# A change to a kernel

A Trainium2 kernel in raw Bass. Each change is traced through the code before it is run; then its result is given, and at the end why.

## The inputs

From the reference program:

~~~python
kernel_name = 'mk_conv_seq_d4_conv_nhwc768_7300a9'
~~~

The reference program's inputs, by name, type and shape:

~~~text
x: float32 [2, 128, 128, 768]
L0_conv_w1: float32 [2, 8, 96, 96]
L0_conv_b1: float32 [2, 8, 96]
L0_conv_w2: float32 [2, 8, 96, 96]
L0_conv_b2: float32 [2, 8, 96]
L1_conv_w1: float32 [2, 8, 96, 96]
L1_conv_b1: float32 [2, 8, 96]
L1_conv_w2: float32 [2, 8, 96, 96]
L1_conv_b2: float32 [2, 8, 96]
L2_conv_w1: float32 [2, 8, 96, 96]
L2_conv_b1: float32 [2, 8, 96]
L2_conv_w2: float32 [2, 8, 96, 96]
L2_conv_b2: float32 [2, 8, 96]
L3_conv_w1: float32 [2, 8, 96, 96]
L3_conv_b1: float32 [2, 8, 96]
L3_conv_w2: float32 [2, 8, 96, 96]
L3_conv_b2: float32 [2, 8, 96]
~~~

## The kernel

This version passes the check below. Lines that stand in the diff are not repeated here, as marked.

~~~python
from contextlib import ExitStack
import numpy as np
import concourse.bass as bass
from concourse import mybir
F32 = mybir.dt.float32
ALU = mybir.AluOpType
ACT = mybir.ActivationFunctionType
P = 128
H = W = 128
KW = W // 2 + 1
HALF = H // 2
NSUM = HALF + 1
CB = 96
NLAYER = 3
LAMBDA = 0.01
ORTHO = float(H * W) ** 0.5
HARTLEY_GAIN = ORTHO / 2
CONST_SHAPES = [("dft_w", 2 * KW), ("dft_h_re", P), ("dft_h_im", P), ("idft_h", P),
                ("idft_w_sum", P), ("idft_w_diff", P), ("identity", CB),
                ("hartley_scale", 1)]
CONST_COLS = sum(n for _, n in CONST_SHAPES)
NCHUNK = HALF // 4 + 1
LOADS = [(0, 16), (112, 16), (16, 16), (96, 16), (32, 32), (64, 32)]
# ... lines 24 to 38 stand in the diff
    if k == 0:
        return [(0, 4, 0), (H - 3, 3, 4)]
    return [(4 * k, 4, 0), (H - 4 * k - 3, 4, 4)]
STORES_BEFORE = [16 * sum(len(chunk_rows(i)) for i in range(k % RING, k, RING)) for k in range(NCHUNK)]
STORES = [16 * sum(len(chunk_rows(i)) for i in range(r, NCHUNK, RING)) for r in range(RING)]
def constants():
    def cos(a):
        return np.cos(2 * np.pi * (a % 128) / 128)
    def sin(a):
        return np.sin(2 * np.pi * (a % 128) / 128)
    n = np.arange(128)
    k65, k63 = np.arange(65), np.arange(1, 64)
    m = {}
    m["dft_w"] = np.hstack([cos(np.outer(n, POS)), -sin(np.outer(n, POS))])
    c_h = cos(np.outer(k65, n))
    c_h[[0, 64]] *= 0.5
    s_h = sin(np.outer(k63, n))
    m["dft_h_re"] = np.vstack([c_h, s_h])
    m["dft_h_im"] = np.vstack([c_h, -s_h])
    m["idft_h"] = np.hstack([cos(np.outer(n, k65)), sin(np.outer(n, k63))])
    edge = cos(np.outer(POS[:2], n))
    c_w, s_w = 2 * cos(np.outer(k63, n)), 2 * sin(np.outer(k63, n))
    m["idft_w_sum"] = np.vstack([edge, c_w, -s_w]) / (H * W)
    m["idft_w_diff"] = np.vstack([-edge, -s_w, -c_w]) / (H * W)
    m["identity"] = np.eye(P, CB)
    m["hartley_scale"] = np.full((P, 1), 1 / ORTHO)
    return np.ascontiguousarray(np.hstack([m[name] for name, _ in CONST_SHAPES]).astype(np.float32))
def layer_scales():
    out = np.zeros((NLAYER, P, 6), np.float32)
# ... lines 68 to 75 stand in the diff
            return ctx.enter_context(nc.sbuf_tensor(name, shape, F32))
        def sem(name):
            return ctx.enter_context(nc.semaphore(name))
        const = sb("const", [P, CONST_COLS])
        mat, at = {}, 0
        for name, cols in CONST_SHAPES:
            mat[name] = const[:, at:at + cols]
            at += cols
        Xt = sb("X", [P, CB * P])
        X = Xt[:, :].rearrange("p (c s) -> p c s", s=P)
        St = sb("S", [P, KW * 2 * P])
        S = St[0:CB, :].rearrange("c (k t s) -> c k t s", t=2, s=P)
        Sflat = St[0:CB, :]
        V = St[:, 0:P * CB].rearrange("p (h c) -> p h c", c=CB)
        Tt = sb("T", [P, KW * 2 * CB])
# ... lines 91 to 112 stand in the diff
        bank = ctx.enter_context(nc.psum_tensor("bank", [P, 8, 512], F32))
# ... lines 114 to 137 stand in the diff
            return bank[0:CB, 4 + j % 4, :]
        def b_cols(j):
            return slice(4 * j * P, min(4 * j + 4, 2 * KW) * P)
        def t_bank(j):
            return bank[:, j % 4, 0:4 * CB]
        def c_bank(j):
# ... lines 144 to 149 stand in the diff
        def take_turn(copy, j, e):
            copy(ZT[:, :, 4 * j:4 * j + 4].rearrange("p c s -> p s c"),
                 t_bank(j).rearrange("p (s c) -> p s c", c=CB)).then_inc(t_taken[e], 1)
# ... lines 153 to 158 stand in the diff
            def load(g, image, chan):
                h0, n = LOADS[g]
                src = x[bass.ds(image, 1), h0:h0 + n, :, bass.ds(chan, CB)]
                sp.dma_start(landing[:, h0:h0 + n, :],
                             src.rearrange("a h w c -> w (a h) c")).then_inc(rows_loaded[g], 16)
            for g in range(len(LOADS)):
                load(g, 0, 0)
            sp.dma_start(const[:, :], consts).then_inc(const_loaded, 16)
            with sp.Fori(0, n_unit) as u:
                image, chan = sp.snap(u % n_img), sp.snap((u // n_img) * CB)
                following = sp.snap((u + 1) % n_unit)
                image1, chan1 = sp.snap(following % n_img), sp.snap((following // n_img) * CB)
                sp.wait_ge(b_done, u * N_B + N_B)
                for g in range(len(LOADS)):
                    load(g, image1, chan1)
                for k in range(NCHUNK):
                    sp.wait_ge(rows_ready, u * NCHUNK + (k + 2))
                    for h0, n, at in chunk_rows(k):
                        dst = out[bass.ds(image, 1), h0:h0 + n, :, bass.ds(chan, CB)]
                        sp.dma_start(dst.rearrange("a h w c -> w (a h) c"),
                                     rows_out[k % RING][:, at:at + n, :]).then_inc(stored[k % RING], 16)
            for r in range(RING):
# ... lines 181 to 254 stand in the diff
            def forward(u):
                pe.wait_ge(x_ready, (u + 1) * NCHUNK)
                for j in range(N_A):
                    if j >= 4:
                        pe.wait_ge(a_taken, u * N_A + (j - 3))
                    for i in range(3):
                        last = mm(a_bank(j)[:, i * 2 * KW:(i + 1) * 2 * KW], X[:, 3 * j + i, :], mat["dft_w"],
                                  start=True, stop=True)
                    last.then_inc(a_done, 1)
                    if j == 1:
                        pe.wait_ge(rows_ready, u * NCHUNK + 1)
                pe.wait_ge(a_taken, u * N_A + N_A)
                for j in range(N_B):
                    if j >= 4:
                        pe.wait_ge(b_taken[j % 2], u * len(range(j % 2, N_B, 2)) + ((j - 4) // 2 + 1))
                    for q in range(4 * j, min(4 * j + 4, 2 * KW)):
                        i = q - 4 * j
# ... lines 272 to 292 stand in the diff
                        o = t_bank(j)[:, i * CB:(i + 1) * CB]
                        pos, part = (s, 0) if s < KW else (s - KW + 2, 1)
                        last = mm(o, S[:, pos, part, :], mat["identity"][0:CB, :], start=True, stop=s >= 2)
                        if s < 2:
                            last = mm(o, S[:, pos, 1, :], mat["identity"][0:CB, :], start=False, stop=True)
                    last.then_inc(t_done, 1)
                for e in range(2):
                    pe.wait_ge(t_taken[e], (u + 1) * (N_T // 2))
                for j in range(N_C):
                    if j >= 4:
                        pe.wait_ge(c_taken[j % 2], u * (N_C // 2) + ((j - 4) // 2 + 1))
                    for i in range(4):
                        last = mm(c_bank(j)[:, i * P:(i + 1) * P], ZT[:, 4 * j + i, :], mat["idft_h"],
                                  start=True, stop=True)
                    last.then_inc(c_done, 1)
                for e in range(2):
                    pe.wait_ge(c_taken[e], (u + 1) * (N_C // 2))
                for k in range(NCHUNK):
                    if k >= 3:
                        pe.wait_ge(rows_ready, u * NCHUNK + (k - 1))
                    even, odds = d_banks(k)
                    h0, n = 4 * k, min(4, NSUM - 4 * k)
                    s = 1 if n == 1 or k == 0 else 0
                    if n > s:
                        mm(odds[:, s * CB:n * CB], mat["idft_w_diff"], V[:, HALF + h0 + s:HALF + h0 + n, :],
                           start=True, stop=True)
                    mm(even[:, 0:n * CB], mat["idft_w_sum"], V[:, h0:h0 + n, :], start=True,
                       stop=True).then_inc(d_done, 1)
# ... lines 321 to 381 stand in the diff
                    take_turn(copy, j, 0)
                for j in range(0, N_C, 2):
                    act.wait_ge(c_done, u * N_C + (j + 1))
                    take_c(copy, j, 0)
                for k in range(NCHUNK - 1):
                    act.wait_ge(d_done, u * NCHUNK + (k + 1))
                    if k >= 2:
                        act.wait_ge(rows_ready, u * NCHUNK + k)
                    s = 1 if k == 0 else 0
                    copy(odd[k % 2][:, s:4, :], d_banks(k)[1][:, s * CB:4 * CB].rearrange("p (h c) -> p h c", c=CB)).then_inc(odd_ready, 1)
        @block.vector
# ... lines 393 to 414 stand in the diff
                dve.wait_ge(edge_step, e0 + 1)
                for t in range(parts):
                    last = dve.scalar_tensor_tensor(edge[:, t], y[t], lo, edge[:, t], ALU.min, ALU.add)
# ... lines 418 to 458 stand in the diff
                    take_turn(dve.tensor_copy, j, 1)
                for j in range(1, N_C, 2):
                    dve.wait_ge(c_done, u * N_C + (j + 1))
                    take_c(dve.tensor_copy, j, 1)
                for k in range(NCHUNK):
                    if k < NCHUNK - 1:
                        dve.wait_ge(odd_ready, u * (NCHUNK - 1) + (k + 1))
                    else:
                        dve.wait_ge(d_done, u * NCHUNK + NCHUNK)
                    dve.wait_ge(stored[k % RING], u * STORES[k % RING] + (1 + STORES_BEFORE[k]))
                    n = min(4, NSUM - 4 * k)
                    s = 1 if n == 1 or k == 0 else 0
                    even = d_banks(k)[0][:, 0:n * CB].rearrange("p (h c) -> p h c", c=CB)
                    o = rows_out[k % RING]
                    if s:
                        last = dve.tensor_copy(o[:, 0, :], even[:, 0, :])
                    if n > s:
                        dve.tensor_tensor(o[:, s:n, :], even[:, s:n, :], odd[k % 2][:, s:n, :], ALU.add)
                        last = dve.tensor_tensor(o[:, 4:4 + n - s, :][:, ::-1, :], even[:, s:n, :], odd[k % 2][:, s:n, :],
                                                 ALU.subtract)
                    last.then_inc(rows_ready, 1)
def build(nc, arrays, shape):
    ins = {}
# ... lines 482 to 488 stand in the diff
    w1 = np.stack([ws[f"L{n}_conv_w1"] for n in range(NLAYER)])
# ... lines 490 to 503 stand in the diff
        "hb1": c(ws["L3_conv_b1"][0][:, :, None]),
        "consts": constants(),
    }
def kernel(**inputs):
    import concourse.bacc as _bacc
    from concourse.bass_utils import run_bass_kernel_spmd as _run
    ws = {k: np.asarray(v) for k, v in inputs.items() if k != "x"}
    arrays = lay_out(np.asarray(inputs["x"]), ws)
    nc = _bacc.Bacc("TRN2", target_bir_lowering=False, num_devices=1)
    build(nc, arrays, arrays["x"].shape)
    r = _run(nc, [arrays], core_ids=[0])
    return r.results[0]["out"]
~~~

## The check

Each version is built for the chip and then run in the instruction-level simulator with its race detector on. The run must end, and the outputs must be finite and agree with the reference within bounds. A version can fail by a data race, a semaphore race, a deadlock, NaN or inf, wrong values, a read of memory that it has not written, or a refusal by the build. The simulator fills memory that was never written with NaN and refuses most reads of bytes that still belong to an earlier tile. The race detector takes semaphore waits and drains, with what follows from them, as order. Queue order serves between TensorE's matmuls and transposes, except in the row-tile case below; on another engine it does not order a compute instruction's write after an earlier compute instruction's read, whatever the distance. It also counts as data races, when nothing orders them, two engines on one PSUM bank and 32-partition quadrant, reads included; two matmuls from different row tiles of one tiling mode into one bank and quadrant; and two Pool instructions in which different Q7 cores both read or both write the same 16 partitions, the cores being counted from each operand's start partition. A wait on an engine's compute instruction covers its earlier compute instructions. Most reads of SBUF or PSUM bytes last written under another tensor's name are refused, padding included.

## Change 1, to the kernel above

~~~diff
--- before.py
+++ after.py
@@ -24,15 +24,27 @@
 LOAD_OF = [1] * 4 + [3] * 4 + [5] * 9
 N_A = CB // 3
 N_B = -(-2 * KW // 4)
-GROUPS = [(0, 2)] + [(p, min(4, KW - p)) for p in range(2, KW, 4)]
+GROUPS = [(p, min(4, KW - p)) for p in range(2, KW, 4)]
+EDGES = len(GROUPS) // 2
+GROUPS[EDGES:EDGES] = [GROUPS.pop(), (0, 2)]
+EDGES = GROUPS.index((0, 2))
 N_G = len(GROUPS)
+N_COMPLEX = NLAYER * N_G
+N_STEP = (NLAYER + 1) * N_G
 N_T = P // 4
 N_C = CB // 4
 POS = np.array([0, HALF] + list(range(1, HALF)))
-RING = 3
-HIN_RING = 3
+RING = 5
+COMB_RING = 3
 def group_of(position):
-    return max(g for g, (p, n) in enumerate(GROUPS) if p <= position)
+    return next(g for g, (p, n) in enumerate(GROUPS) if p <= position < p + n)
+def product(s, t=0):
+    return 3 * min(s, N_COMPLEX) + max(0, s - N_COMPLEX) + t
+def step_before(s, t):
+    n = product(s, t) - 4
+    return None if n < 0 else next(b for b in range(s, -1, -1) if product(b) <= n)
+def b_groups(position, e):
+    return len(range(e, position // 2 + 1, 2))
 def chunk_rows(k):
     if k == NCHUNK - 1:
         return [(HALF, 1, 0)]
@@ -68,8 +80,9 @@
     for layer in range(NLAYER):
         f, g = (1 / ORTHO, ORTHO) if layer == 0 else (1.0, 1.0)
         out[layer] = [f, -f, g, -g, LAMBDA * g, -LAMBDA * g]
+        out[layer, CB, 3] = g
     return out
-def spectral_layers(nc, x, w1, w2, b1, scales, hw1, hw2, hb1, consts, out, n_img, n_blk):
+def spectral_layers(nc, x, w1, w2, b1, b2, scales, hw1, hw2, hb1, consts, out, n_img, n_blk):
     n_unit = n_img * n_blk
     with ExitStack() as ctx:
         def sb(name, shape):
@@ -91,22 +104,28 @@
         T = Tt[:, :].rearrange("p (k t c) -> p k t c", t=2, c=CB)
         ZT = Tt[:, 0:CB * P].rearrange("p (c s) -> p c s", s=P)
         landing = Tt[:, 0:H * CB].rearrange("p (h c) -> p h c", c=CB)
-        O1 = [sb(f"O1_{i}", [CB + 1, 2, 4 * P]) for i in range(2)]
-        hin = [sb(f"hin{i}", [CB, 4 * P]) for i in range(HIN_RING)]
+        O1 = [sb(f"O1_{i}", [CB + 1, 3, 4 * P]) for i in range(2)]
+        comb = [sb(f"comb{i}", [CB, 4 * P]) for i in range(COMB_RING)]
         edge = sb("edge", [CB, 2, 2, P])
-        odd = [sb(f"odd{i}", [P, 4, CB]) for i in range(2)]
-        rows_out = [sb(f"rows_out{i}", [P, 8, CB]) for i in range(RING)]
+        scratch = sb("scratch", [P, 24 * P])
+        odd = [scratch[:, 4 * i * CB:4 * (i + 1) * CB].rearrange("p (h c) -> p h c", c=CB) for i in range(2)]
+        rows_out = [St[:, (P + 8 * i) * CB:(P + 8 * i + 8) * CB].rearrange("p (h c) -> p h c", c=CB) for i in range(RING)]
+        mix_shared, mlp_shared = [[scratch[0:CB, (2 * m + i) * 4 * P:(2 * m + i + 1) * 4 * P] for i in range(2)]
+                                  for m in range(2)]
+        Y = scratch[0:CB, 16 * P:24 * P].rearrange("c (t k) -> c t k", t=2)
         w1_in = sb("w1_in", [CB, 2, CB])
-        w2_in = sb("w2_in", [CB + 1, 2, CB])
+        w2_in = sb("w2_in", [CB, 2, CB])
         b1_in = sb("b1_in", [CB, 2])
         scale_in = sb("scale_in", [P, 6])
         hw1_in = sb("hw1_in", [CB, CB])
         hw2_in = sb("hw2_in", [CB + 1, CB])
         hb1_in = sb("hb1_in", [CB, 1])
-        M1 = sb("M1", [CB, 2, 2, CB])
-        M2 = sb("M2", [CB + 1, 2, 2, CB])
-        bias1 = sb("bias1", [CB, 2])
-        lam = sb("lam", [P, 2])
+        M1 = [sb(f"M1_{i}", [CB, 3, CB]) for i in range(2)]
+        M2 = [sb(f"M2_{i}", [CB + 1, 3, CB]) for i in range(2)]
+        M1_next = sb("M1_next", [CB, 3, CB])
+        M2_next = sb("M2_next", [CB + 1, 3, CB])
+        bias1 = [sb(f"bias1_{i}", [CB, 2]) for i in range(2)]
+        lam = [sb(f"lam{i}", [P, 2]) for i in range(2)]
         HM1 = sb("HM1", [CB, CB])
         HM2 = sb("HM2", [CB + 1, CB])
         hbias1 = sb("hbias1", [CB, 1])
@@ -114,24 +133,30 @@
         const_loaded = sem("const_loaded")
         rows_loaded = [sem(f"rows_loaded{g}") for g in range(len(LOADS))]
         weights_loaded, hweights_loaded = sem("weights_loaded"), sem("hweights_loaded")
-        w1_ready, w2_ready, hw_ready = sem("w1_ready"), sem("w2_ready"), sem("hw_ready")
+        w_ready, hw_ready = sem("w_ready"), sem("hw_ready")
         ones_set = sem("ones_set")
         x_ready = sem("x_ready")
         a_done, a_lower, a_taken = sem("a_done"), sem("a_lower"), sem("a_taken")
         b_done, b_taken = sem("b_done"), [sem("b_taken_act"), sem("b_taken_dve")]
         t_done, t_taken = sem("t_done"), [sem("t_taken_act"), sem("t_taken_dve")]
         c_done, c_taken = sem("c_done"), [sem("c_taken_act"), sem("c_taken_dve")]
-        hin_ready = sem("hin_ready")
+        comb_ready = sem("comb_ready")
+        mix_shared_done, mix_shared_ready = sem("mix_shared_done"), sem("mix_shared_ready")
+        mlp_shared_done, mlp_shared_ready = sem("mlp_shared_done"), sem("mlp_shared_ready")
+        mix_taken, relu_done, y_ready = sem("mix_taken"), sem("relu_done"), sem("y_ready")
+        next_ready = sem("next_ready")
         mix_done, o1_ready = sem("mix_done"), sem("o1_ready")
         mlp_done, z_upper = sem("mlp_done"), sem("z_upper")
         s_updated = sem("s_updated")
         edge_step = sem("edge_step")
         d_done, odd_ready, rows_ready = sem("d_done"), sem("odd_ready"), sem("rows_ready")
         stored = [sem(f"stored{r}") for r in range(RING)]
-        def mix_banks(i):
-            return [bank[0:CB, 2 * (i % 2) + t, :] for t in range(2)]
-        def mlp_banks(i):
-            return [bank[0:CB, 4 + 2 * (i % 2) + t, :] for t in range(2)]
+        def mix_bank(s, t=0):
+            return bank[0:CB, product(s, t) % 4, 0:GROUPS[s % N_G][1] * P]
+        def mlp_bank(s, t=0):
+            return bank[0:CB, 4 + product(s, t) % 4, 0:GROUPS[s % N_G][1] * P]
+        def columns(s):
+            return slice(0, GROUPS[s % N_G][1] * P)
         def a_bank(j):
             return bank[:, j % 4, 0:3 * 2 * KW]
         def b_bank(j):
@@ -144,6 +169,10 @@
             return bank[:, 4 + j % 4, :]
         def d_banks(k):
             return [bank[:, (4, 6, 2)[k % 3] + t, :] for t in range(2)]
+        def wait_for_stores(eng, u, j):
+            if b_cols(j).stop > P * CB >= b_cols(j - 2 if j > 1 else j).stop:
+                for ring in range(RING):
+                    eng.wait_ge(stored[ring], u * STORES[ring] + 1)
         def take_b(copy, j, b0, e):
             cols = b_cols(j)
             copy(Sflat[:, cols], b_bank(j)[:, 0:cols.stop - cols.start]).then_inc(b_taken[e], 1)
@@ -153,6 +182,23 @@
         def take_c(copy, j, e):
             copy(V[:, :, 4 * j:4 * j + 4].rearrange("p h c -> p c h"),
                  c_bank(j).rearrange("p (c h) -> p c h", h=P)).then_inc(c_taken[e], 1)
+        def fold(eng, k, u, shared=False):
+            if shared or k == LOAD_OF.index(LOAD_OF[k]):
+                for g in (LOAD_OF[k] - 1, LOAD_OF[k]):
+                    eng.wait_ge(rows_loaded[g], (u + 1) * 16)
+            h0, n = 4 * k, min(4, NSUM - 4 * k)
+            if n == 1 or k == 0:
+                a = landing[:, h0, :]
+                ins = eng.tensor_tensor(X[:, :, h0], a, a, ALU.add)
+                if n == 1:
+                    ins.then_inc(x_ready, 1)
+                    return
+                h0, n = 1, 3
+            a = landing[:, h0:h0 + n, :]
+            b = landing[:, H - h0 - n + 1:H - h0 + 1, :][:, ::-1, :]
+            eng.tensor_tensor(X[:, :, h0:h0 + n].rearrange("p c s -> p s c"), a, b, ALU.add)
+            eng.tensor_tensor(X[:, :, HALF + h0:HALF + h0 + n].rearrange("p c s -> p s c"), a, b,
+                               ALU.subtract).then_inc(x_ready, 1)
         block = ctx.enter_context(nc.Block())
         @block.sync
         def _(sp):
@@ -181,74 +227,84 @@
                 sp.wait_ge(stored[r], 1 + n_unit * STORES[r])
         @block.gpsimd
         def _(pool):
-            def fold(k, u):
-                if k == LOAD_OF.index(LOAD_OF[k]):
-                    for g in (LOAD_OF[k] - 1, LOAD_OF[k]):
-                        pool.wait_ge(rows_loaded[g], (u + 1) * 16)
-                h0, n = 4 * k, min(4, NSUM - 4 * k)
-                if n == 1 or k == 0:
-                    a = landing[:, h0, :]
-                    ins = pool.tensor_tensor(X[:, :, h0], a, a, ALU.add)
-                    if n == 1:
-                        ins.then_inc(x_ready, 1)
-                        return
-                    h0, n = 1, 3
-                a = landing[:, h0:h0 + n, :]
-                b = landing[:, H - h0 - n + 1:H - h0 + 1, :][:, ::-1, :]
-                pool.tensor_tensor(X[:, :, h0:h0 + n].rearrange("p c s -> p s c"), a, b, ALU.add)
-                pool.tensor_tensor(X[:, :, HALF + h0:HALF + h0 + n].rearrange("p c s -> p s c"), a, b,
-                                   ALU.subtract).then_inc(x_ready, 1)
-            for k in range(NCHUNK):
-                fold(k, 0)
+            for k in range(0, NCHUNK, 2):
+                fold(pool, k, 0, shared=True)
+            def combine(u, s):
+                p0, n = GROUPS[s % N_G]
+                if s < N_G:
+                    for e in range(2):
+                        pool.wait_ge(b_taken[e], u * len(range(e, N_B, 2)) + b_groups(p0 + n - 1, e))
+                else:
+                    pool.wait_ge(s_updated, u * N_STEP + (s - N_G + 2))
+                if s >= COMB_RING:
+                    pool.wait_ge(mix_done, u * N_STEP + (s - COMB_RING + 1))
+                pool.tensor_tensor(comb[s % COMB_RING][:, 0:n * P].rearrange("c (k s) -> c k s", s=P),
+                                   S[:, p0:p0 + n, 0, :], S[:, p0:p0 + n, 1, :],
+                                   ALU.add if s < N_COMPLEX else ALU.subtract).then_inc(comb_ready, 1)
+            def load_weights(index, layer):
+                pool.dma_start(w1_in[:, :, :], w1[bass.ds(index, 1)].rearrange("a c t o -> c (a t) o")).then_inc(weights_loaded, 16)
+                pool.dma_start(w2_in[:, :, :], w2[bass.ds(index, 1)].rearrange("a c t o -> c (a t) o")).then_inc(weights_loaded, 16)
+                pool.dma_start(M2_next[CB:CB + 1, 1:3, :], b2[bass.ds(index, 1)]).then_inc(weights_loaded, 16)
+                pool.dma_start(b1_in[:, :], b1[bass.ds(index, 1)].rearrange("a c t -> c (a t)")).then_inc(weights_loaded, 16)
+                pool.dma_start(scale_in[:, :], scales[layer]).then_inc(weights_loaded, 16)
+            def prepare_weights(u, layer):
+                it = u * NLAYER + layer
+                pool.wait_ge(weights_loaded, (it + 1) * 80)
+                for nxt, w in ((M1_next, w1_in), (M2_next, w2_in)):
+                    pool.tensor_tensor(nxt[0:CB, 1, :], w[0:CB, 1, :], w[0:CB, 0, :], ALU.subtract)
+                    pool.tensor_scalar(nxt[0:CB, 0, :], w[0:CB, 0, :], 1.0, None, ALU.mult)
+                    last = pool.tensor_tensor(nxt[0:CB, 2, :], w[0:CB, 0, :], w[0:CB, 1, :], ALU.add)
+                last.then_inc(next_ready, 1)
+                pool.wait_ge(next_ready, it + 1)
+                b = layer % 2
+                if layer:
+                    pool.wait_ge(s_updated, u * N_STEP + (layer - 1) * N_G + 1)
+                scale_weights(M1[b], M1_next, 0)
+                scale_weights(M2[b], M2_next, 2)
+                pool.tensor_copy(bias1[b][:, :], b1_in[:, :])
+                pool.tensor_copy(lam[b][:, :], scale_in[:, 4:6]).then_inc(w_ready, 1)
+                pool.wait_ge(w_ready, it + 1)
+            def scale_weights(m, nxt, column):
+                rows = m.shape[0]
+                pool.tensor_tensor(m[:, 0:2, :].rearrange("c t o -> c (t o)"), nxt[:, 0:2, :].rearrange("c t o -> c (t o)"),
+                                   scale_in[0:rows, column:column + 1].to_broadcast([rows, 2 * CB]), ALU.mult)
+                return pool.tensor_tensor(m[:, 2, :], nxt[:, 2, :],
+                                          scale_in[0:rows, column + 1:column + 2].to_broadcast([rows, CB]), ALU.mult)
             pool.wait_ge(const_loaded, 16)
+            pool.wait_ge(ones_set, 3)
             with pool.Fori(0, n_unit) as u:
                 block_of = pool.snap(u // n_img)
-                for layer in range(NLAYER):
-                    it = u * NLAYER + layer
-                    g0 = (u * (NLAYER + 1) + layer) * N_G
-                    index = pool.snap(layer * n_blk + block_of)
-                    pool.dma_start(w1_in[:, :, :], w1[bass.ds(index, 1)].rearrange("a c t o -> c (a t) o")).then_inc(weights_loaded, 16)
-                    pool.dma_start(w2_in[:, :, :], w2[bass.ds(index, 1)].rearrange("a c t o -> c (a t) o")).then_inc(weights_loaded, 16)
-                    pool.dma_start(b1_in[:, :], b1[bass.ds(index, 1)].rearrange("a c t -> c (a t)")).then_inc(weights_loaded, 16)
-                    pool.dma_start(scale_in[:, :], scales[layer]).then_inc(weights_loaded, 16)
-                    pool.wait_ge(weights_loaded, (it + 1) * 64)
-                    if layer:
-                        pool.wait_ge(mix_done, g0)
-                    f, nf, g, ng = (scale_in[:, n:n + 1] for n in range(4))
-                    pool.tensor_tensor(M1[:, 0, :, :].rearrange("c t o -> c (t o)"), w1_in[:, :, :].rearrange("c t o -> c (t o)"),
-                                       f[0:CB].to_broadcast([CB, 2 * CB]), ALU.mult)
-                    pool.tensor_scalar(M1[:, 1, 0, :], w1_in[:, 1, :], nf[0:CB], None, ALU.mult)
-                    pool.tensor_scalar(M1[:, 1, 1, :], w1_in[:, 0, :], f[0:CB], None, ALU.mult).then_inc(w1_ready, 1)
-                    if layer:
-                        pool.wait_ge(s_updated, g0 + 1)
-                    pool.tensor_tensor(M2[:, 0, :, :].rearrange("c t o -> c (t o)"), w2_in[:, :, :].rearrange("c t o -> c (t o)"),
-                                       g[0:CB + 1].to_broadcast([CB + 1, 2 * CB]), ALU.mult)
-                    pool.tensor_copy(bias1[:, :], b1_in[:, :])
-                    pool.tensor_copy(lam[:, :], scale_in[:, 4:6])
-                    pool.tensor_scalar(M2[0:CB, 1, 0, :], w2_in[0:CB, 1, :], ng[0:CB], None, ALU.mult)
-                    pool.tensor_scalar(M2[0:CB, 1, 1, :], w2_in[0:CB, 0, :], g[0:CB], None, ALU.mult).then_inc(w2_ready, 1)
-                    if layer == 0:
-                        pool.wait_ge(a_done, u * N_A + N_A)
-                    for k in range(layer * NCHUNK // NLAYER, (layer + 1) * NCHUNK // NLAYER):
-                        fold(k, u + 1)
-                    pool.wait_ge(w2_ready, it + 1)
-                pool.dma_start(hw1_in[:, :], hw1[bass.ds(block_of, 1)].rearrange("a c o -> c (a o)")).then_inc(hweights_loaded, 16)
-                pool.dma_start(hw2_in[:, :], hw2[bass.ds(block_of, 1)].rearrange("a c o -> c (a o)")).then_inc(hweights_loaded, 16)
-                pool.dma_start(hb1_in[:, :], hb1[bass.ds(block_of, 1)].rearrange("a c o -> c (a o)")).then_inc(hweights_loaded, 16)
-                pool.wait_ge(hweights_loaded, (u + 1) * 48)
-                pool.tensor_tensor(HM1[:, :], hw1_in[:, :], mat["hartley_scale"][0:CB].to_broadcast([CB, CB]), ALU.mult)
-                pool.tensor_copy(hbias1[:, :], hb1_in[:, :])
-                pool.tensor_scalar(HM2[:, :], hw2_in[:, :], HARTLEY_GAIN, None, ALU.mult).then_inc(hw_ready, 1)
-                g0 = (u * (NLAYER + 1) + NLAYER) * N_G
-                for i, (p0, n) in enumerate(GROUPS):
-                    pool.wait_ge(s_updated, g0 + (i + 2 - N_G))
-                    if i >= HIN_RING:
-                        pool.wait_ge(mix_done, g0 + (i + 1 - HIN_RING))
-                    pool.tensor_tensor(hin[i % HIN_RING][:, 0:n * P].rearrange("c (k s) -> c k s", s=P),
-                                       S[:, p0:p0 + n, 0, :], S[:, p0:p0 + n, 1, :],
-                                       ALU.subtract).then_inc(hin_ready, 1)
+                load_weights(pool.snap(block_of), 0)
+                prepare_weights(u, 0)
+                for ahead in range(2):
+                    combine(u, ahead)
+                for s in range(N_COMPLEX):
+                    layer, i = divmod(s, N_G)
+                    pool.wait_ge(relu_done, u * N_COMPLEX + (s + 1))
+                    o = O1[s % 2]
+                    pool.tensor_tensor(o[0:CB, 2, columns(s)], o[0:CB, 0, columns(s)], o[0:CB, 1, columns(s)],
+                                       ALU.add).then_inc(o1_ready, 1)
+                    combine(u, s + 2)
+                    k = s - N_G
+                    if 0 <= k < NCHUNK:
+                        fold(pool, k, u + 1)
+                    if i == 0 and layer + 1 < NLAYER:
+                        load_weights(pool.snap((layer + 1) * n_blk + block_of), layer + 1)
+                    if i == 0 and layer + 1 == NLAYER:
+                        pool.dma_start(hw1_in[:, :], hw1[bass.ds(block_of, 1)].rearrange("a c o -> c (a o)")).then_inc(hweights_loaded, 16)
+                        pool.dma_start(hw2_in[:, :], hw2[bass.ds(block_of, 1)].rearrange("a c o -> c (a o)")).then_inc(hweights_loaded, 16)
+                        pool.dma_start(hb1_in[:, :], hb1[bass.ds(block_of, 1)].rearrange("a c o -> c (a o)")).then_inc(hweights_loaded, 16)
+                    if i == EDGES and layer + 1 < NLAYER:
+                        prepare_weights(u, layer + 1)
+                    if i == EDGES and layer + 1 == NLAYER:
+                        pool.wait_ge(hweights_loaded, (u + 1) * 48)
+                        pool.tensor_tensor(HM1[:, :], hw1_in[:, :], mat["hartley_scale"][0:CB].to_broadcast([CB, CB]), ALU.mult)
+                        pool.tensor_copy(hbias1[:, :], hb1_in[:, :])
+                        pool.tensor_scalar(HM2[:, :], hw2_in[:, :], HARTLEY_GAIN, None, ALU.mult).then_inc(hw_ready, 1)
+                for s in range(N_COMPLEX + 2, N_STEP):
+                    combine(u, s)
                 pool.wait_ge(hw_ready, u + 1)
-                pool.wait_ge(mlp_done, g0 + N_G)
+                pool.wait_ge(mlp_done, u * N_STEP + N_STEP)
         @block.tensor
         def _(pe):
             mm = pe.matmul
@@ -272,21 +328,57 @@
                         last = mm(b_bank(j)[:, i * P:(i + 1) * P], T[:, q // 2, q % 2, :],
                                   mat[("dft_h_re", "dft_h_im")[q % 2]], start=True, stop=True)
                     last.then_inc(b_done, 1)
-            def layer_groups(g0, mix, mlp, before_mlp):
-                for i in range(N_G + 1):
-                    if i < N_G:
-                        mix(i, *GROUPS[i]).then_inc(mix_done, 1)
-                    if i >= 1:
-                        j = i - 1
-                        if j == 0:
-                            before_mlp()
-                        pe.wait_ge(o1_ready, g0 + (j + 1))
-                        pe.wait_ge(s_updated, g0 + (1 if j < 2 else j))
-                        mlp(j, *GROUPS[j]).then_inc(mlp_done, 1)
-            def inverse(u, s0):
+            def wait_for_bank(u, s, t, waited, complex_taken, taken, taken_base):
+                b = step_before(s, t)
+                if b is None or b in waited:
+                    return
+                waited.add(b)
+                if b < N_COMPLEX:
+                    pe.wait_ge(complex_taken, u * N_COMPLEX + (b + 1))
+                else:
+                    pe.wait_ge(taken, u * N_STEP + (b + 1 + taken_base))
+            def layers(u):
+                mix_waited, mlp_waited = set(), set()
+                for s in range(N_STEP + 1):
+                    if s < N_STEP:
+                        b = s // N_G % 2
+                        if s % N_G == 0:
+                            if s < N_COMPLEX:
+                                pe.wait_ge(w_ready, u * NLAYER + (s // N_G + 1))
+                            else:
+                                pe.wait_ge(hw_ready, u + 1)
+                        pe.wait_ge(comb_ready, u * N_STEP + (s + 1))
+                        v = comb[s % COMB_RING][:, columns(s)]
+                        wait_for_bank(u, s, 0, mix_waited, mix_taken, o1_ready, 0)
+                        if s < N_COMPLEX:
+                            p0, n = GROUPS[s % N_G]
+                            mm(mix_bank(s), M1[b][:, 0, :], v, start=True, stop=True).then_inc(mix_shared_done, 1)
+                            for t in (1, 2):
+                                wait_for_bank(u, s, t, mix_waited, mix_taken, o1_ready, 0)
+                                last = mm(mix_bank(s, t).rearrange("c (k s) -> c k s", s=P), M1[b][:, t, :],
+                                          S[:, p0:p0 + n, t - 1, :], start=True, stop=True)
+                        else:
+                            last = mm(mix_bank(s), HM1[:, :], v, start=True, stop=True)
+                        last.then_inc(mix_done, 1)
+                    if s >= 1:
+                        j = s - 1
+                        b = j // N_G % 2
+                        o1 = O1[j % 2]
+                        pe.wait_ge(o1_ready, u * N_STEP + (j + 1))
+                        wait_for_bank(u, j, 0, mlp_waited, y_ready, s_updated, 1)
+                        if j < N_COMPLEX:
+                            mm(mlp_bank(j), M2[b][0:CB, 0, :], o1[0:CB, 2, columns(j)], start=True,
+                               stop=True).then_inc(mlp_shared_done, 1)
+                            for t in (1, 2):
+                                wait_for_bank(u, j, t, mlp_waited, y_ready, s_updated, 1)
+                                last = mm(mlp_bank(j, t), M2[b][:, t, :], o1[:, t - 1, columns(j)], start=True, stop=True)
+                        else:
+                            last = mm(mlp_bank(j), HM2[:, :], o1[:, 0, columns(j)], start=True, stop=True)
+                        last.then_inc(mlp_done, 1)
+            def inverse(u):
                 for j in range(N_T):
                     slots = range(4 * j, 4 * j + 4)
-                    pe.wait_ge(s_updated, s0 + (2 + max(group_of(s if s < KW else s - KW + 2) for s in slots)))
+                    pe.wait_ge(s_updated, u * N_STEP + (N_COMPLEX + 2 + max(group_of(s if s < KW else s - KW + 2) for s in slots)))
                     if j >= 4:
                         pe.wait_ge(t_taken[j % 2], u * (N_T // 2) + ((j - 4) // 2 + 1))
                     for i, s in enumerate(slots):
@@ -321,61 +413,51 @@
             pe.wait_ge(const_loaded, 16)
             with pe.Fori(0, n_unit) as u:
                 forward(u)
-                with pe.Fori(0, NLAYER) as layer:
-                    it = pe.snap(u * NLAYER + layer + 1)
-                    g0 = pe.snap((u * (NLAYER + 1) + layer) * N_G)
-                    for e in range(2):
-                        pe.wait_ge(b_taken[e], (u + 1) * len(range(e, N_B, 2)))
-                    pe.wait_ge(w1_ready, it)
-                    def mix(i, p0, n):
-                        for t in range(2):
-                            o = mix_banks(i)[t][:, 0:n * P].rearrange("c (k s) -> c k s", s=P)
-                            for part in range(2):
-                                last = mm(o, M1[:, part, t, :], S[:, p0:p0 + n, part, :], start=part == 0, stop=part == 1)
-                        return last
-                    def mlp(i, p0, n):
-                        for t in range(2):
-                            o = mlp_banks(i)[t][:, 0:n * P]
-                            mm(o, M2[:, 0, t, :], O1[i % 2][:, 0, 0:n * P], start=True, stop=False)
-                            last = mm(o, M2[0:CB, 1, t, :], O1[i % 2][0:CB, 1, 0:n * P], start=False, stop=True)
-                        return last
-                    layer_groups(g0, mix, mlp, lambda: pe.wait_ge(w2_ready, it))
-                g0 = pe.snap((u * (NLAYER + 1) + NLAYER) * N_G)
-                pe.wait_ge(hw_ready, u + 1)
-                def hmix(i, p0, n):
-                    pe.wait_ge(hin_ready, u * N_G + (i + 1))
-                    return mm(mix_banks(i)[0][:, 0:n * P], HM1[:, :], hin[i % HIN_RING][:, 0:n * P],
-                              start=True, stop=True)
-                def hmlp(i, p0, n):
-                    return mm(mlp_banks(i)[0][:, 0:n * P], HM2[:, :], O1[i % 2][:, 0, 0:n * P], start=True, stop=True)
-                layer_groups(g0, hmix, hmlp, lambda: None)
-                inverse(u, g0)
+                layers(u)
+                inverse(u)
         @block.scalar
         def _(act):
             def copy(o, i):
                 return act.activation(o, i, ACT.Copy)
-            def relu_groups(g0, parts, bias):
-                for i, (p0, n) in enumerate(GROUPS):
-                    act.wait_ge(mix_done, g0 + (i + 1))
-                    if i >= 2:
-                        act.wait_ge(mlp_done, g0 + (i - 1))
-                    for t in range(parts):
-                        last = act.activation(O1[i % 2][0:CB, t, 0:n * P], mix_banks(i)[t][:, 0:n * P], ACT.Relu,
-                                              bias=bias[:, t:t + 1])
-                    last.then_inc(o1_ready, 1)
+            def layers(u):
+                for s in range(N_COMPLEX + 1):
+                    c = u * N_COMPLEX + s
+                    if s < N_COMPLEX:
+                        act.wait_ge(mix_shared_done, c + 1)
+                        if s >= 2:
+                            act.wait_ge(mix_taken, c - 1)
+                        copy(mix_shared[s % 2][:, columns(s)], mix_bank(s)).then_inc(mix_shared_ready, 1)
+                    if s >= 1:
+                        j = s - 1
+                        act.wait_ge(mlp_shared_done, c)
+                        if j >= 2:
+                            act.wait_ge(y_ready, c - 2)
+                        copy(mlp_shared[j % 2][:, columns(j)], mlp_bank(j)).then_inc(mlp_shared_ready, 1)
+                    if s < N_COMPLEX:
+                        b = s // N_G % 2
+                        if s % N_G == 0:
+                            act.wait_ge(w_ready, u * NLAYER + (s // N_G + 1))
+                        act.wait_ge(mix_taken, c + 1)
+                        for t in range(2):
+                            o = O1[s % 2][0:CB, t, columns(s)]
+                            last = act.activation(o, o, ACT.Relu, bias=bias1[b][:, t:t + 1])
+                        last.then_inc(relu_done, 1)
+                act.wait_ge(hw_ready, u + 1)
+                for s in range(N_COMPLEX, N_STEP):
+                    act.wait_ge(mix_done, u * N_STEP + (s + 1))
+                    act.wait_ge(mlp_done, u * N_STEP + (s - 1))
+                    act.activation(O1[s % 2][0:CB, 0, columns(s)], mix_bank(s), ACT.Relu,
+                                   bias=hbias1[:, 0:1]).then_inc(o1_ready, 1)
             with act.Fori(0, n_unit) as u:
                 for j in range(N_A):
                     act.wait_ge(a_lower, u * N_A + (j + 1))
                     copy(T[0:NSUM, :, :, 3 * j:3 * j + 3].rearrange("p k t c -> p c t k"),
                          a_bank(j)[0:NSUM].rearrange("p (c t k) -> p c t k", t=2, k=KW)).then_inc(a_taken, 1)
                 for j in range(0, N_B, 2):
+                    wait_for_stores(act, u, j)
                     act.wait_ge(b_done, u * N_B + (j + 1))
                     take_b(copy, j, None, 0)
-                with act.Fori(0, NLAYER) as layer:
-                    act.wait_ge(w2_ready, u * NLAYER + layer + 1)
-                    relu_groups(act.snap((u * (NLAYER + 1) + layer) * N_G), 2, bias1)
-                act.wait_ge(hw_ready, u + 1)
-                relu_groups(act.snap((u * (NLAYER + 1) + NLAYER) * N_G), 1, hbias1)
+                layers(u)
                 act.wait_ge(x_ready, (u + 2) * NCHUNK)
                 for j in range(0, N_T, 2):
                     act.wait_ge(t_done, u * N_T + (j + 1))
@@ -393,22 +475,25 @@
         def _(dve):
             for i in range(2):
                 dve.memset(O1[i][CB:CB + 1, :, :], 1.0).then_inc(ones_set, 1)
-            dve.wait_ge(ones_set, 2)
+            dve.memset(M2_next[CB:CB + 1, 0, :], 0.0).then_inc(ones_set, 1)
+            dve.wait_ge(ones_set, 3)
             dve.memset(edge[:, 0, :, :], 0.0).then_inc(s_updated, 1)
             dve.memset(edge[:, 1, :, :], 0.0).then_inc(rows_ready, 1)
             for r in range(RING):
                 dve.memset(rows_out[r][:, :, :], 0.0).then_inc(stored[r], 1)
-            def add_shrunk(i, g0, p0, n, parts, hi, lo):
+            def add_shrunk(u, s, y, hi, lo):
+                p0, n = GROUPS[s % N_G]
                 for op, limit, signal in ((ALU.max, hi, z_upper), (ALU.min, lo, s_updated)):
-                    for t in range(parts):
-                        s = S[:, p0:p0 + n, t, :]
-                        last = dve.scalar_tensor_tensor(s, mlp_banks(i)[t][:, 0:n * P].rearrange("c (k s) -> c k s", s=P),
-                                                        limit, s, op, ALU.add)
+                    for t, part in enumerate(y):
+                        v = S[:, p0:p0 + n, t, :]
+                        last = dve.scalar_tensor_tensor(v, part.rearrange("c (k s) -> c k s", s=P), limit, v, op, ALU.add)
                     last.then_inc(signal, 1)
                     if signal is z_upper:
-                        dve.wait_ge(z_upper, g0 + (i + 1))
-            def add_edges(g0, e0, parts, hi, lo, factor):
-                y = [mlp_banks(0)[t][:, 0:2 * P].rearrange("c (k s) -> c k s", s=P) for t in range(parts)]
+                        dve.wait_ge(z_upper, u * N_STEP + (s + 1))
+            def add_edges(u, s, y, hi, lo, factor):
+                parts = len(y)
+                y = [part.rearrange("c (k s) -> c k s", s=P) for part in y]
+                e0 = u * (3 * (NLAYER + 1)) + 3 * (s // N_G)
                 for t in range(parts):
                     last = dve.tensor_scalar(edge[:, t], y[t], hi, None, ALU.max)
                 last.then_inc(edge_step, 1)
@@ -418,41 +503,66 @@
                 last.then_inc(edge_step, 1)
                 dve.wait_ge(edge_step, e0 + 2)
                 for t in range(parts):
-                    s = S[:, 0:2, t, :]
-                    last = dve.scalar_tensor_tensor(s, edge[:, t], factor, s, ALU.mult, ALU.add)
+                    v = S[:, 0:2, t, :]
+                    last = dve.scalar_tensor_tensor(v, edge[:, t], factor, v, ALU.mult, ALU.add)
                 last.then_inc(edge_step, 1)
                 dve.wait_ge(edge_step, e0 + 3)
                 for t in range(parts):
                     f = factor if t == 0 else -factor
-                    s = S[:, 0:2, t, :]
-                    dve.scalar_tensor_tensor(s[:, :, 0:1], edge[:, t, :, 0:1], f, s[:, :, 0:1], ALU.mult, ALU.add)
-                    last = dve.scalar_tensor_tensor(s[:, :, 1:P], edge[:, t, :, 1:P][:, :, ::-1], f, s[:, :, 1:P],
+                    v = S[:, 0:2, t, :]
+                    dve.scalar_tensor_tensor(v[:, :, 0:1], edge[:, t, :, 0:1], f, v[:, :, 0:1], ALU.mult, ALU.add)
+                    last = dve.scalar_tensor_tensor(v[:, :, 1:P], edge[:, t, :, 1:P][:, :, ::-1], f, v[:, :, 1:P],
                                                     ALU.mult, ALU.add)
                 last.then_inc(z_upper, 1)
-                dve.wait_ge(z_upper, g0 + 1)
+                dve.wait_ge(z_upper, u * N_STEP + (s + 1))
                 dve.memset(edge[:, 0, 0, 0:1], 0.0).then_inc(s_updated, 1)
-            def update_groups(g0, e0, parts, hi, lo, factor):
-                for i, (p0, n) in enumerate(GROUPS):
-                    dve.wait_ge(mlp_done, g0 + (i + 1))
-                    if i == 0:
-                        add_edges(g0, e0, parts, hi, lo, factor)
+            def layers(u):
+                for s in range(N_STEP + 1):
+                    c, g = u * N_COMPLEX + s, u * N_STEP + s
+                    if s < N_COMPLEX:
+                        dve.wait_ge(mix_shared_ready, c + 1)
+                        if s >= 2:
+                            dve.wait_ge(mlp_done, g - 1)
+                        dve.wait_ge(mix_done, g + 1)
+                        for t, own in ((1, 1), (0, 2)):
+                            last = dve.tensor_tensor(O1[s % 2][0:CB, t, columns(s)], mix_bank(s, own),
+                                                     mix_shared[s % 2][:, columns(s)], ALU.add)
+                        last.then_inc(mix_taken, 1)
+                    if s == 0:
+                        continue
+                    j = s - 1
+                    add = add_edges if j % N_G == EDGES else add_shrunk
+                    if j < N_COMPLEX:
+                        dve.wait_ge(mlp_shared_ready, c)
+                        dve.wait_ge(mlp_done, g)
+                        if j >= 1:
+                            dve.wait_ge(s_updated, g)
+                        for t, own in ((1, 1), (0, 2)):
+                            last = dve.tensor_tensor(Y[:, t, columns(j)], mlp_bank(j, own),
+                                                     mlp_shared[j % 2][:, columns(j)], ALU.add)
+                        last.then_inc(y_ready, 1)
+                        if j % N_G == 0:
+                            dve.wait_ge(w_ready, u * NLAYER + (j // N_G + 1))
+                        dve.wait_ge(y_ready, c)
+                        b = j // N_G % 2
+                        y = [Y[:, t, columns(j)] for t in range(2)]
+                        add(u, j, y, lam[b][0:CB, 0:1], lam[b][0:CB, 1:2], *([0.5] if add is add_edges else []))
                     else:
-                        add_shrunk(i, g0, p0, n, parts, hi, lo)
+                        dve.wait_ge(mlp_done, g)
+                        limit = LAMBDA * HARTLEY_GAIN
+                        add(u, j, [mlp_bank(j)], limit, -limit, *([1.0] if add is add_edges else []))
+            for k in range(1, NCHUNK, 2):
+                fold(dve, k, 0, shared=True)
             with dve.Fori(0, n_unit) as u:
                 for j in range(N_A):
                     dve.wait_ge(a_done, u * N_A + (j + 1))
                     dve.tensor_copy(T[HALF:P, :, :, 3 * j:3 * j + 3].rearrange("p k t c -> p c t k"),
                                     a_bank(j)[HALF:P].rearrange("p (c t k) -> p c t k", t=2, k=KW)[:, :, ::-1, :]).then_inc(a_lower, 1)
                 for j in range(1, N_B, 2):
+                    wait_for_stores(dve, u, j)
                     dve.wait_ge(b_done, u * N_B + (j + 1))
                     take_b(dve.tensor_copy, j, None, 1)
-                with dve.Fori(0, NLAYER) as layer:
-                    it = dve.snap(u * (NLAYER + 1) + layer)
-                    dve.wait_ge(w2_ready, u * NLAYER + layer + 1)
-                    update_groups(dve.snap(it * N_G), dve.snap(it * 3), 2, lam[0:CB, 0:1], lam[0:CB, 1:2], 0.5)
-                it = u * (NLAYER + 1) + NLAYER
-                update_groups(dve.snap(it * N_G), dve.snap(it * 3), 1, LAMBDA * HARTLEY_GAIN,
-                              -LAMBDA * HARTLEY_GAIN, 1.0)
+                layers(u)
                 dve.wait_ge(x_ready, (u + 2) * NCHUNK)
                 for j in range(1, N_T, 2):
                     dve.wait_ge(t_done, u * N_T + (j + 1))
@@ -482,7 +592,7 @@
     for name, a in arrays.items():
         ins[name] = nc.dram_tensor(name, a.shape, F32, kind="ExternalInput").ap()
     out = nc.dram_tensor("out", shape, F32, kind="ExternalOutput").ap()
-    spectral_layers(nc, ins["x"], ins["w1"], ins["w2"], ins["b1"], ins["scales"], ins["hw1"], ins["hw2"],
+    spectral_layers(nc, ins["x"], ins["w1"], ins["w2"], ins["b1"], ins["b2"], ins["scales"], ins["hw1"], ins["hw2"],
                     ins["hb1"], ins["consts"], out, shape[0], shape[3] // CB)
 def lay_out(x, ws):
     c = np.ascontiguousarray
@@ -490,14 +600,14 @@
     w2 = np.stack([ws[f"L{n}_conv_w2"] for n in range(NLAYER)])
     b1 = np.stack([ws[f"L{n}_conv_b1"] for n in range(NLAYER)])
     b2 = np.stack([ws[f"L{n}_conv_b2"] for n in range(NLAYER)])
-    w2 = np.concatenate([w2, b2[:, :, :, None, :]], axis=3)
     hw2 = np.concatenate([ws["L3_conv_w2"][0], ws["L3_conv_b2"][0][:, None, :]], axis=1)
     n = NLAYER * w1.shape[2]
     return {
         "x": c(x),
         "w1": c(w1.transpose(0, 2, 3, 1, 4)).reshape(n, CB, 2, CB),
-        "w2": c(w2.transpose(0, 2, 3, 1, 4)).reshape(n, CB + 1, 2, CB),
+        "w2": c(w2.transpose(0, 2, 3, 1, 4)).reshape(n, CB, 2, CB),
         "b1": c(b1.transpose(0, 2, 3, 1)).reshape(n, CB, 2),
+        "b2": c(b2[:, ::-1].transpose(0, 2, 1, 3)).reshape(n, 1, 2, CB),
         "scales": layer_scales(),
         "hw1": c(ws["L3_conv_w1"][0]),
         "hw2": c(hw2),
~~~

### Trace

1. Hunks in order.
- GROUPS reordered, step helpers added, RING 5, COMB_RING 3.
- `layer_scales` sets column 3 of row 96 to g; a `b2` argument is added.
- Buffers: O1 gets 3 slots; `comb`; `scratch` holds `odd`, `mix_shared`, `mlp_shared`, `Y`; `rows_out` moves into St; M1, M2, bias1, lam are doubled; M1_next and M2_next are new.
- Semaphores and bank functions: product mod 4.
- `wait_for_stores`; `fold` is shared by Pool and Vector.
- Pool, PE, Act and Vector layer loops are unrolled to three products per complex step.
- Host: w2 loses its bias row, b2 becomes `[n,1,2,CB]`.

2. Constants. The range from 2 to 62 gives 16 groups. Popping (62,3) and inserting two at index 8 gives (2..30), (62,3), (0,2), (34..58). So N_G=17, EDGES=9, N_COMPLEX=51, N_STEP=68. `group_of` searches by interval, so the new order is safe.

3. Space, in bytes per partition. S 66560, X 49152, T 49920, const 867*4=3468: 169100. O1 12288, comb 6144, edge 2048, scratch 12288: 201868. w1_in, w2_in 1536: 203404. hw1_in, hw2_in, HM1, HM2 1536: 204940. M1, M2 4608 and the next pair 2304: 211852. Small ones (8+24+4+16+16+4) 72: 211924. The Trainium skill gives about 208 KiB usable, 212992. About 1,000 bytes remain; rounding to 32 bytes costs near 200. It fits, narrowly.

4. Views. V ends at column 12288; rows_out[4] ends at 12288+3840=16128, below 16640. Scratch: shared copies occupy 0..2047, Y 2048..3071, odd 0..767. Each view keeps its parent tensor's name.

5. Does take_b overwrite rows not yet stored? Its stop is 512(j+1) for every j below the last, 32. On Act, j=24 has stop 12800 against 11776 for j=22; on Vector, j=25 has 13312 against 12288. The condition is true exactly there, and `eng.wait_ge(stored[ring], u * STORES[ring] + 1)` covers the init memset and all earlier units' stores. SP issues the stores of unit u before waiting for b_done of u+1, so there is no cycle. The reverse direction, rows_out over S, follows c_done, after every S read.

6. Initial folds. Pool takes k=0,2..16 and Vector 1,3..15; 9+8 increments make 17. Pool k=4 reads rows 109..112, and row 112 is load 1, waited at k=0. Pool k=8 reads row 96 of load 3, waited at k=4. Vector k=5 reads 105..108, load 3, waited. Inside units all 17 folds are on Pool at s=17..33, behind relu_done, hence after phase A. The removed a_done wait is covered.

7. Algebra. M1 slots are f·w0, f(w1-w0), -f(w0+w1). Shared is w0(xr+xi). Slot 1 on xr plus shared is imaginary and goes to O1[1]; slot 2 on xi plus shared is real and goes to O1[0]. M2 is alike: row 96 slot 1 is b2 imaginary times g, slot 2 b2 real times column 3, which row 96 overrides to g. `b2[:, ::-1]` matches. Slot 0 of row 96 is zeroed by the memset counted in ones_set 3. Signs agree.

8. Banks. Step s uses products 3s..3s+2. For s=1: t=0 is bank 3, no earlier user; t=1 bank 0 waits for step 0; t=2 bank 1 the same. For s=52, product 154, n=150, step 50. For mlp step 55, n=153, step 51, waiting s_updated u*68+53, which counts the initial 1. mix_taken and y_ready follow mix_shared_ready and mlp_shared_ready, so Act's read of the shared bank is included. Collisions between engines need the same bank and quadrant; none is left unordered.

9. The removed b_taken wait in PE: could mlp(0) overwrite banks 4..6 still holding B results? mlp(0) waits o1_ready, from relu_done (Act, after its take_b) and mix_taken (Vector, after its own). Closed. Mix 0 reads S only after comb_ready, whose combine waits `b_groups(p0 + n - 1, e)`; position 5 gives j up to 2, counts 2 and 1. Correct.

10. Reuse of O1, comb, Y. Vector writes O1[s%2] after `dve.wait_ge(mlp_done, g - 1)`, step s-2. Comb at s waits mix_done s-2, so step s-3. Y at j waits `s_updated, g`, steps through j-1. At j=0 of a later unit, the previous unit's later z_upper waits already cover step 50. The next question is o1_ready with two incrementing engines: could Act's step 51 precede Pool's step 50? Act's loop at s=51 waits mlp_shared_done for step 50, which PE issued after o1_ready 51. Ordered.

11. Weights. prepare(1) at s=9 writes buffer 1 after s_updated u*68+1, the previous unit finished. prepare(2) at s=26 writes buffer 0 after s_updated u*68+18, layer 0 finished. prepare(0) follows mlp_done of the whole previous unit, and combine(67) had waited for step 50's update, so lam is free. Five loads make 80. next_ready and w_ready are both waited before inputs are reloaded; Pool operands start at partition 0, so cores keep their partitions.

12. Progress. Pool makes comb 0 and 1 ahead, then relu(s), sum(s), comb(s+2). PE mixes s, then mlp s-1. Act copies mix(s), mlp(s-1), then relu(s). Vector mixes s, then updates s-1. Trip s=1: mix 1 needs mix_taken 1, given before any mlp; mlp 0 needs o1 0 only. Trip s=26: the prepare wait needs step 16, ten steps back. Tail: comb 67 needs step 50. No cycle.

13. scratch across units: odd is read by Vector in D, then Act writes mix_shared in u+1. Act's phase A waits a_lower from Vector, after those reads. Closed.

14. b2's load: source `b2[bass.ds(index, 1)]` is [1,1,2,96], destination `M2_next[CB:CB + 1, 1:3, :]` is [1,2,96]. Element counts and order agree (192 each); only an extra unit dimension differs, where neighbours use rearrange. Whether the builder insists on equal rank is not printed; the Trainium skill does not say. Left as residual doubt.

15. Tail: inverse waits u*68+53+group; slot 0..3 gives 62, step 60 done. Mix banks of the last steps are free through o1_ready 68. mlp banks are free by the time C begins, since some slot needs group 16.

16. Weighing: no race, cycle or wrong count was found. The riskiest new access is take_b into the St columns that hold rows_out, closed by `eng.wait_ge(stored[ring], u * STORES[ring] + 1)`. Residual risks are the rank of the b2 load and the small space margin, both build refusals. The forecast is a pass.

Verdict before the run: it passes the check (chance of passing: 80 in 100).

### Result

The version passed the check.

## Why change 1 passed

A near version read memory that it had not written, or went out of bounds:

~~~text
RuntimeError: Attempt to read data for sbuf tensor T (id: 9) accessed memory that's uninitialized
~~~

From that version to this one:

~~~diff
--- before.py
+++ after.py
@@ -183,6 +183,6 @@
             copy(V[:, :, 4 * j:4 * j + 4].rearrange("p h c -> p c h"),
                  c_bank(j).rearrange("p (c h) -> p c h", h=P)).then_inc(c_taken[e], 1)
-        def fold(eng, k, u):
-            if k == LOAD_OF.index(LOAD_OF[k]):
+        def fold(eng, k, u, shared=False):
+            if shared or k == LOAD_OF.index(LOAD_OF[k]):
                 for g in (LOAD_OF[k] - 1, LOAD_OF[k]):
                     eng.wait_ge(rows_loaded[g], (u + 1) * 16)
@@ -229,5 +229,5 @@
         def _(pool):
             for k in range(0, NCHUNK, 2):
-                fold(pool, k, 0)
+                fold(pool, k, 0, shared=True)
             def combine(u, s):
                 p0, n = GROUPS[s % N_G]
@@ -553,5 +553,5 @@
                         add(u, j, [mlp_bank(j)], limit, -limit, *([1.0] if add is add_edges else []))
             for k in range(1, NCHUNK, 2):
-                fold(dve, k, 0)
+                fold(dve, k, 0, shared=True)
             with dve.Fori(0, n_unit) as u:
                 for j in range(N_A):
~~~

The most breakable place is the initial fold, now split between two engines. In the original test a fold waits for its loads only if `k == LOAD_OF.index(LOAD_OF[k])`, that is for k = 0, 4 and 8. All three are even. In the near version Pool took the even chunks and so held every wait, while Vector took 1, 3 .. 15 and held none.

Vector's only earlier wait is on `ones_set`, so nothing kept it from reading `landing`, a view of T, before the loads arrived. The message names T as uninitialized; the reader is likely Vector's fold of k=1, rows 4..7 and 121..124. Each engine needs its own wait: Pool's does not hold Vector, as the Trainium skill's architecture page says of engines in general.

This version passes `shared=True` on both initial loops, and `if shared or k == ...` makes every such fold wait for its two loads. Vector's later chunks are covered too: its k=9 reads 36..39 and 89..92, loads 4 and 5, both waited. The in-loop `fold(pool, k, u + 1)` needs no flag, because all 17 chunks run on Pool in order and its waits at 0, 4 and 8 cover the rest, as in the kernel before the change.

On a chip. No chip run of this version is shown, and a pass in the simulator leaves that open.

The trace in hindsight. The forecast was right. Step 6 decided it: it split the 17 folds 9 and 8, and closed Vector's read with "Vector k=5 reads 105..108, load 3, waited". Recounted, that holds, but only through `shared`, which the step never names; nor does it note that the original test fires for even chunks alone. The pass settles step 14's doubt on the rank of the b2 load, which rested on unprinted builder behaviour, and step 3's margin of about 1,000 bytes before rounding.

To carry over. When a loop whose waits stand only on some iterations is split between engines, list for each engine which iterations still execute a wait, and check that every engine waits for each load before it first reads that load's rows.
